# A change to a kernel

A Trainium2 kernel in raw Bass. Each change is traced through the code before it is run; then its result is given, and at the end why.

## The inputs

From the reference program:

~~~python
kernel_name = 'mk_adaln_ffn_d2_seqx_r8_6ee376'
~~~

The reference program's inputs, by name, type and shape:

~~~text
x: float32 [32, 128, 128]
fside_BxS_0: float32 [32, 128]
cond_1024: float32 [32, 128]
L0_cond_coeffs: float32 [3, 3, 3]
L0_ffn_Wg: float32 [128, 8]
L0_ffn_bg: float32 [8]
L0_ffn_W1: float32 [8, 128, 256]
L0_ffn_b1: float32 [8, 256]
L0_ffn_W2: float32 [8, 256, 128]
L0_ffn_b2: float32 [8, 128]
L1_cond_Wx: float32 [128, 128]
L1_cond_Wh: float32 [128, 128]
L1_cond_b: float32 [128]
L1_ffn_ln_scale: float32 [128]
L1_ffn_ln_bias: float32 [128]
L1_ffn_gate_w: float32 [8, 128]
L1_ffn_Wg: float32 [8, 128, 256]
L1_ffn_Wu: float32 [8, 128, 256]
L1_ffn_Wd: float32 [8, 256, 128]
L1_ffn_sWg: float32 [128, 256]
L1_ffn_sWu: float32 [128, 256]
L1_ffn_sWd: float32 [256, 128]
~~~

## The kernel

This version passes the check below. Parts that the changes do not touch are left out, as marked.

~~~python
from contextlib import ExitStack
import concourse.bass as bass
from concourse import mybir
ALU = mybir.AluOpType
ACT = mybir.ActivationFunctionType
F32 = mybir.dt.float32
F32R = mybir.dt.float32r
I32 = mybir.dt.int32
U32 = mybir.dt.uint32
AX_X = mybir.AxisListType.X
P = 128
B, T, D = 32, 128, 128
E, HID, TOPK = 8, 256, 2
NC = HID // P
STEPS = 16
BLK = STEPS * B
TOK = T * B
NB = TOK // BLK
NT = BLK // P
GROUP = 2
NG, GT = NB // GROUP, GROUP * NT
# ... lines 22 to 27 left out
SLOTS = TOPK * TOK // P + E
PAD_ROWS = E * REGION
PAD_DEST = 1.0e6
ROWS_RING, OUT_RING = 12, 4
# ... lines 32 to 38 left out
for _name, _size in (("ident", P), ("tri", P), ("ones", P), ("center", P), ("ramp", E), ("region", E), ("ids", GT * TOPK),
                     ("dest", SLOTS), ("full", TOK // P), ("upto", E * E), ("slot", SLOTS), ("power", NT), ("pad", ROW)):
# ... lines 41 to 51 stand in the diff
    return (s % 4) * P + (s // 4) * B
# ... lines 53 to 59 stand in the diff
        self.eng, self.sem, self.base, self.n = eng, sem, 0, 0
    def __call__(self, ins):
        self.n += 1
        ins.then_inc(self.sem, 1)
        self.eng.wait_ge(self.sem, self.base + self.n)
    def at(self, base):
        self.base, self.n = base, 0
# ... lines 67 to 84 left out
def build(nc, consts, x, fside_BxS_0, cond_1024, L0_cond_coeffs, L0_ffn_Wg, L0_ffn_bg, L0_ffn_W1, L0_ffn_b1,
# ... lines 86 to 89 left out
    with ExitStack() as ctx:
        def sb(name, shape, dt=F32):
            return ctx.enter_context(nc.sbuf_tensor(name, shape, dt))
        def sem(name):
            return ctx.enter_context(nc.semaphore(name))
        def by_layer(name):
            return [sem(f"{name}{k}") for k in range(2)]
        def carve(buf, *shapes):
            at = 0
            for shape in shapes:
# ... lines 100 to 102 left out
                part, at = buf[:, at:at + size], at + size
                if len(shape) == 2:
                    part = part.rearrange("p (a b) -> p a b", a=shape[0])
                elif len(shape) == 4:
                    part = part.rearrange("p (a b c d) -> p a b c d", a=shape[0], b=shape[1], c=shape[2])
                yield part
        banks = ctx.enter_context(nc.psum_tensor("banks", [P, 8, BLK], F32))
# ... lines 110 to 113 left out
        pair_ps, acc, rnn_ps = banks[:, 0:2, :], banks[:, 2:4, :], banks[:, 5:7, :]
# ... lines 115 to 124 left out
        wx, wh = sb("wx", [P, P]), sb("wh", [P, P])
        wgate0, gate_b0 = sb("wgate0", [P, E]), sb("gate_b0", [P, E])
        gate_b1, wgate1, wgate1c = sb("gate_b1", [P, E]), sb("wgate1", [P, E]), sb("wgate1c", [P, E])
        prow, pcol, lnb_tile = sb("prow", [P, P]), sb("pcol", [P, P]), sb("lnb_tile", [P, P])
# ... lines 129 to 133 left out
        hT, base = sb("hT", [P, (NB + 1) * BLK]), sb("base", [P, NB, BLK])
        parts_buf = sb("parts", [P, NB * TOPK * BLK])
        parts = parts_buf.rearrange("p (n k t) -> p n k t", n=NB, k=TOPK)
# ... lines 137 to 139 left out
        xr, x1r, x1T = (stream[:, k * BLK:(k + 1) * BLK] for k in range(3))
# ... lines 141 to 143 left out
        hrow1, silu_out, gated, state_at = carve(first_w, (2, NT, TOPK, ROW), (2, BLK), (2, BLK), (1, BLK))
        in_hi, in_lo = sb("in_hi", [P, 2 * BLK], F32R), sb("in_lo", [P, 2 * BLK], F32R)
        state_tile = state_at[:, 0, :]
        rt = {k: sb("rt_" + k, [P, GT, E]) for k in ("logit", "score", "one1", "d2", "two", "mask", "rank", "pick0", "pick1")}
# ... lines 148 to 153 stand in the diff
        tiles_of = GT, NT
        ids = [sb(f"ids{k}", [P, tiles_of[k], TOPK]) for k in range(2)]
        poss = [[sb(f"pos{k}{q}", [P, tiles_of[k], TOPK], U32) for q in range(2)] for k in range(2)]
        pos_f = sb("pos_f", [P, GT, TOPK])
# ... lines 158 to 169 left out
        (cleared, scond_ready, sfac_ready, params_turned, pcol_copied, pcol_ready, shared_cast, shared_split, gate1_ready, gate1_taken) = [
            sem(s) for s in ("cleared", "scond_ready", "sfac_ready", "params_turned", "pcol_copied", "pcol_ready", "shared_cast",
                             "shared_split", "gate1_ready", "gate1_taken")]
        (x_turned, x_copied, poly_ready, poly_taken, z_ready, z_turned, z_copied, logits_ready) = [
            sem(s) for s in ("x_turned", "x_copied", "poly_ready", "poly_taken", "z_ready", "z_turned", "z_copied", "logits_ready")]
        rank_ready, rank_taken = by_layer("rank_ready"), by_layer("rank_taken")
# ... lines 176 to 181 stand in the diff
                             "b_free", "var_ready", "rstd_ready")]
        (q_cast, q_split, pair_ready, silu_done, prod_done, down1_done, base_done, wgu_cast, wgu_split, high_ready, slot_silu) = [
            sem(s) for s in ("q_cast", "q_split", "pair_ready", "silu_done", "prod_done", "down1_done", "base_done",
# ... lines 185 to 188 left out
        one_added, summed = sem("one_added"), sem("summed")
        rows_in = [[sem(f"rows_in{k}{s}") for s in range(ROWS_RING)] for k in range(2)]
        results_out = [[sem(f"results_out{k}{s}") for s in range(OUT_RING)] for k in range(2)]
        parts1_in = [sem(f"parts1_in{n}") for n in range(NB)]
# ... lines 193 to 208 left out
        def _(sp):
# ... lines 210 to 272 left out
            sp.dma_start(parts[:, 0, :, :], result_rows[0][0]).then_inc(parts0_in, 16)
            with sp.Fori(1, NB) as n:
                sp.wait_ge(parts0_in, 16 * n)
                sp.dma_start(parts[:, bass.ds(n, 1), :, :].squeeze(1), result_rows[0][bass.ds(n, 1)].squeeze(0)).then_inc(parts0_in, 16)
            finish_regions(1)
            sp.wait_ge(q_split, NB)
            slot_rows(1)
            for n in range(NB):
                sp.dma_start(parts[:, n, :, :], result_rows[1][n]).then_inc(parts1_in[n], 16)
            sp.wait_ge(y_out, NB * 16)
        @block.gpsimd
        def _(pool):
# ... lines 285 to 294 left out
            def scatter(layer, n, q, rows_written, at_least, middle=lambda: None):
                pool.wait_ge(rows_written, at_least)
                pool.wait_ge(pos_ready[layer], n + 1)
                pool.sem_inc(scatter_go, 1)
# ... lines 299 to 304 stand in the diff
            def inv_std(n):
                pool.wait_ge(var_ready, n + 1)
                pool.tensor_tensor(rstd[:, :], var[:, :], const["power"], ALU.pow).then_inc(rstd_ready, 1)
            def add_one(n):
                pool.wait_ge(parts0_in, 16 * (n + 1))
                pool.tensor_tensor(parts[:, n, 0, :], base[:, n, :], parts[:, n, 0, :], ALU.add).then_inc(one_added, 1)
            def scatter_results(layer):
                with pool.Fori(0, SLOTS // UNROLL) as it:
                    for s in range(UNROLL):
                        pool.wait_ge(y_ready[layer], it * UNROLL + s + 1)
                        pool.sem_inc(scatter_go, 1)
                        out_slot = s % OUT_RING
                        pool.indirect_dma_start(results[layer], bass.IndirectOffsetOnAxis(ap=y_dest[:, out_slot:out_slot + 1], axis=0),
                                                y_row[:, out_slot, :], None).then_inc(results_out[layer][out_slot], 16)
# ... lines 319 to 321 left out
                    factor(n, c)
            for g in range(NG):
# ... lines 324 to 335 stand in the diff
        def _(act):
# ... lines 337 to 342 stand in the diff
                    act.wait_ge(z_ready, n - 1)
                nc.scalar.copy(xT[:, n % 2, :], turn_x_ps).then_inc(x_copied, 1)
            def copy_z(n):
                g, half = divmod(n, GROUP)
                act.wait_ge(z_turned, n + 1)
                if g >= 2 and half == 0:
                    act.wait_ge(scattered[0][g % 2], 16 * GT * TOPK * (g // 2))
                src = bank_c.rearrange("p (t d) -> p t d", t=NT)
                for k in range(TOPK):
                    ins = nc.scalar.copy(hrow0[:, g % 2, half * NT:(half + 1) * NT, k, 0:D], src)
                ins.then_inc(z_copied, 1)
            def router_tanh(layer, n):
                act.wait_ge(d_ready[layer], n + 1)
                part = slice(0, tiles_of[layer])
                nc.scalar.activation(rt["th"][:, part, :], rt["d"][:, part, :], ACT.Tanh,
                                     scale=0.5 / (TEMP if layer == 0 else 1.0)).then_inc(th_ready[layer], 1)
# ... lines 359 to 366 left out
            def gelu(j, s, first):
# ... lines 368 to 370 left out
                nc.scalar.activation(act_row[:, s % 2, :], silu_row[:, s % 2, :], ACT.Gelu).then_inc(slot_act[0], 1)
# ... lines 372 to 384 left out
            def tanh_step(n, p, s):
                act.wait_ge(rnn_ready, STEPS * n + s + 1)
                nc.scalar.activation(hT[:, hcols(n, step_col(s), B)], rnn_ps[:, p, step_col(s):step_col(s) + B],
                                     ACT.Tanh, bias=pcol[:, ROW_CB:ROW_CB + 1]).then_inc(h_done, 1)
            def copy_x1(n):
                act.wait_ge(x1_turned, n + 1)
                nc.scalar.copy(x1T, bank_c).then_inc(x1_copied, 1)
            def keep_base(n):
                act.wait_ge(x1_ready, n + 1)
                nc.scalar.copy(base[:, bass.ds(n, 1), :].squeeze(1), x1r).then_inc(base_kept, 1)
            def copy_state(n):
                act.wait_ge(h_done, STEPS * (n + 1) + 1)
                if has(n, 1):
                    act.wait_ge(b_ready, b_use(n - 1) + 2)
                nc.scalar.copy(state_tile, hT[:, hcols(n)]).then_inc(state_copied, 1)
            def cast_state(n, p):
                act.wait_ge(h_done, STEPS * (n + 1) + 1)
                if has(n, 2):
                    act.wait_ge(pair_ready, NC * (n - 1))
                nc.scalar.copy(in_hi[:, half(p)], hT[:, hcols(n)]).then_inc(q_cast, 1)
            def copy_rows(n, p, k):
                if k == 0:
                    act.wait_ge(b_ready, b_use(n) + 1)
                    if has(n, 2):
                        act.wait_ge(scattered[1][p], 16 * NT * TOPK // 2 * (n - p))
                ins = nc.scalar.copy(hrow1[:, p, :, k, 0:D], bank_b.rearrange("p (t d) -> p t d", t=NT))
                if k == TOPK - 1:
                    ins.then_inc(b_free, 1)
            def silu(n, c):
                w = NC * n + c
                act.wait_ge(pair_ready, w + 1)
                if has(n, 1):
# ... lines 417 to 426 stand in the diff
                        if s == CAST_AT:
                            cast_state(i - 1, 1 - p)
                        if s in COPY_ROWS_AT:
# ... lines 430 to 432 left out
                        if s == ROUTER_TANH_AT:
                            router_tanh(1, i - 1)
                    if ahead:
                        if s == COPY_X1_AT:
# ... lines 437 to 442 stand in the diff
                    act.wait_ge(up_ready[1], j - 1)
                nc.scalar.copy(state_hi[:, s % 2, :], turned_ps[:, s % 2, 0:P]).then_inc(high_ready, 1)
            def slot_silu_of(j, s, first):
# ... lines 446 to 448 left out
                nc.scalar.activation(silu_row[:, s % 2, :], up_ps[:, s % 2, 0:HID], ACT.Silu).then_inc(slot_silu, 1)
# ... lines 450 to 458 left out
            nc.scalar.copy(pcol[:, :], param_ps[:, 0:P]).then_inc(pcol_copied, 1)
# ... lines 460 to 463 left out
            for g in range(NG):
# ... lines 465 to 475 left out
                    act.wait_ge(wgu_in, 32)
# ... lines 477 to 482 stand in the diff
            with act.Fori(1, SLOTS // UNROLL - 1) as it:
                slots0(it)
# ... lines 485 to 493 stand in the diff
            with act.Fori(1, SLOTS // UNROLL - 1) as it:
                slots1(it)
            slots1(SLOTS // UNROLL - 1, last=True)
            copy_act(1, SLOTS - 1, UNROLL - 1, False)
            for n in range(NB):
                act.wait_ge(summed, n + 1)
                act.dma_start(y_rows[n], base[:, n, :]).then_inc(y_out, 16)
        @block.vector
        def _(dve):
# ... lines 503 to 538 left out
            def variance1(n, p):
                dve.wait_ge(b_free, b_use(n) + 1)
                for t in range(NT):
                    ins = dve.bn_stats(stats[:, t, :], hrow1[:, p, t, 0, 0:D])
                link(ins)
                for t in range(NT):
                    ins = dve.bn_aggr(moments[:, t, :], stats[:, t, :])
                link(ins)
                dve.tensor_scalar(var[:, :], moments[:, :, 1:2].squeeze(2), LN_EPS, None, ALU.add).then_inc(var_ready, 1)
            def logits1(n):
                use = b_use(n) + 1
                dve.wait_ge(b_ready, use + 1)
                dve.wait_ge(rstd_ready, n + 1)
                logit = rt["logit"][:, 0:NT, :]
                dve.tensor_tensor(logit, bank_b[:, 0:NT * E].rearrange("p (t e) -> p t e", e=E),
                                  per_tile(rstd, NT), ALU.mult).then_inc(b_free, 1)
                dve.wait_ge(b_free, use + 1)
                link(dve.tensor_tensor(logit, logit, per_expert(gate_b1, NT), ALU.add))
            def choose(layer, n):
# ... lines 558 to 573 left out
                dve.tensor_tensor(rt["mask"][:, 0:tiles, :], one1, two, ALU.add).then_inc(chosen_ready[layer], 1)
            def gates(layer, n, q):
# ... lines 576 to 584 left out
                link(dve.tensor_reduce(rs["sum"][:, 0:tiles], rt["e"][:, 0:tiles, 0:E], AX_X, ALU.add))
# ... lines 586 to 588 left out
                if has(n, 2):
                    dve.wait_ge(scattered[layer][q], 16 * tiles * TOPK // 2 * (n - q))
                dve.tensor_copy(hrow[:, :, 0, D:D + 1].squeeze(2), rs["inv"][:, 0:tiles])
                dve.tensor_tensor(hrow[:, :, 1, D:D + 1].squeeze(2), e2, rs["inv"][:, 0:tiles], ALU.mult)
# ... lines 593 to 604 stand in the diff
                    ins = dve.tensor_tensor(picks[k][:, 0:tiles, :], rank, rt[chosen][:, 0:tiles, :], ALU.mult)
                link(ins)
                if not (isinstance(n, int) and n == (NG, NB)[layer] - 1):
                    dve.tensor_tensor(choices[layer][:, :], choices[layer][:, :], new_choices[:, :], ALU.add)
                for k in range(TOPK):
# ... lines 610 to 621 stand in the diff
                                       const["full"].unsqueeze(1).to_broadcast(by_full), ALU.is_gt))
                link(dve.tensor_reduce(blocks[:, :], filled[:, :, :], AX_X, ALU.add))
# ... lines 624 to 629 stand in the diff
                link(dve.tensor_tensor(passed[:, :, :], passed[:, :, :], blocks[:, :].unsqueeze(1).to_broadcast(by_slot), ALU.mult))
                link(dve.tensor_reduce(starts[:, :], passed[:, :, :], AX_X, ALU.add))
                link(dve.tensor_tensor(starts[:, :], const["slot"], starts[:, :], ALU.subtract))
                link(dve.tensor_scalar(slot_row[:, :], slot_e[:, :], float(REGION), None, ALU.mult))
                link(dve.scalar_tensor_tensor(out=slot_row[:, :], in0=starts[:, :], scalar=float(P), in1=slot_row[:, :],
                                              op0=ALU.mult, op1=ALU.add))
                link(dve.tensor_scalar(slot_row[:, :], slot_row[:, :], float(PAD_ROWS), None, ALU.min))
                link(dve.tensor_scalar(slot_e[:, :], slot_e[:, :], float(E - 1), None, ALU.min))
                dve.tensor_copy(table[:, TABLE_LEAD:ROWS_AT_COL], slot_e)
                dve.tensor_copy(table[:, ROWS_AT_COL:PADS_AT_COL], slot_row).then_inc(table_ready[layer], 1)
            def add_bias(j, s, e, first):
# ... lines 641 to 643 left out
                dve.tensor_tensor(silu_row[:, s % 2, :], up_ps[:, s % 2, 0:HID], b1[:, bass.ds(e * HID, HID)], ALU.add).then_inc(biased, 1)
            def gate_result(layer, it, s, e=None):
# ... lines 646 to 648 left out
                if has(it, 1) or s >= OUT_RING:
                    dve.wait_ge(results_out[layer][out_slot], 16 * (it * (UNROLL // OUT_RING) + s // OUT_RING))
# ... lines 651 to 657 left out
            def slots0(it, first=False, last=False):
                experts = table_values(dve, 0, it * UNROLL, UNROLL + DOWN_LAG[0], E - 1)
                for s in range(UNROLL):
                    add_bias(it * UNROLL + s, s, experts[s + DOWN_LAG[0]], first)
                    if s >= DOWN_LAG[0]:
                        gate_result(0, it, s - DOWN_LAG[0], experts[s])
                    elif not first:
# ... lines 665 to 671 stand in the diff
                at = bass.ds(n, 1)
                dve.tensor_tensor(x1r, parts[:, at, 0:1, :].squeeze(2).squeeze(1), parts[:, at, 1:2, :].squeeze(2).squeeze(1), ALU.add).then_inc(x1_ready, 1)
            def split_state(n, p):
                dve.wait_ge(q_cast, n + 1)
                dve.tensor_tensor(in_lo[:, half(p)], hT[:, hcols(n)], in_hi[:, half(p)].bitcast(F32), ALU.subtract).then_inc(q_split, 1)
            def multiply(n, c):
                w = NC * n + c
                dve.wait_ge(silu_done, w + 1)
                if has(n, 1):
                    dve.wait_ge(down1_done, w - 1)
                dve.tensor_tensor(gated[:, c, :], silu_out[:, c, :], pair_ps[:, 1, :], ALU.mult).then_inc(prod_done, 1)
            def add_shared(n, p):
                dve.wait_ge(down1_done, NC * (n + 1))
                dve.wait_ge(base_kept, n + 1)
# ... lines 686 to 700 stand in the diff
                    logits1(i - 1)
# ... lines 702 to 707 stand in the diff
                    dve.wait_ge(up_ready[1], j - 1)
                dve.tensor_tensor(state_lo[:, s % 2, :], turned_ps[:, s % 2, 0:P], state_hi[:, s % 2, :].bitcast(F32),
# ... lines 710 to 726 left out
            def add_parts(n):
                dve.wait_ge(parts1_in[n], 16)
                link(dve.tensor_tensor(base[:, n, :], base[:, n, :], parts[:, n, 0, :], ALU.add))
                dve.tensor_tensor(base[:, n, :], base[:, n, :], parts[:, n, 1, :], ALU.add).then_inc(summed, 1)
# ... lines 731 to 743 left out
            for g in range(3):
                ins = dve.tensor_copy(delta[32 * g:32 * g + 32, :], const_sb[32 * g:32 * g + 32, 32 * g:32 * g + 32])
            ins.then_inc(scond_ready, 1)
# ... lines 747 to 750 left out
            dve.tensor_copy(hT[:, step_col(STEPS - 1):step_col(STEPS - 1) + B], pcol[:, ROW_H0:ROW_H0 + B]).then_inc(h_done, 1)
            dve.tensor_scalar(wgate1[:, :], pcol[:, ROW_GATE:ROW_GATE + E], pcol[:, ROW_LNS:ROW_LNS + 1], None, ALU.mult)
            dve.tensor_scalar(lnb_tile[:, :], const["ones"], pcol[:, ROW_LNB:ROW_LNB + 1], None, ALU.mult).then_inc(pcol_ready, 1)
# ... lines 754 to 756 left out
            for g in range(NG):
# ... lines 758 to 763 left out
                    factors(n)
                gates(0, g, g % 2)
# ... lines 766 to 771 stand in the diff
            dve.tensor_copy(wgate1c[:, :], gate1_ps[:, E:2 * E]).then_inc(gate1_taken, 1)
            dve.wait_ge(shared_cast, 1)
            dve.tensor_tensor(sw_lo[:, :], sw_raw[:, 0:2 * HID], sw_hi[:, :].bitcast(F32), ALU.subtract).then_inc(shared_split, 1)
# ... lines 775 to 787 left out
            link.at(start + per * (SLOTS // UNROLL - 1) - DOWN_LAG[0])
            experts = slots0(SLOTS // UNROLL - 1, last=True)
            for s in range(UNROLL - DOWN_LAG[0], UNROLL):
# ... lines 791 to 799 stand in the diff
            with dve.Fori(1, SLOTS // UNROLL - 1) as it:
                slots1(it)
            slots1(SLOTS // UNROLL - 1, last=True)
# ... lines 803 to 807 left out
        def _(pe):
            def mm(dst, w, v, start=True, stop=True, **kw):
                return nc.tensor.matmul(dst, w, v, start=start, stop=stop, **kw)
            def turn(bank, tiles, ready):
                for t, tile in enumerate(tiles):
                    ins = nc.tensor.transpose(bank[:, t * P:(t + 1) * P], tile, ident)
                ins.then_inc(ready, 1)
# ... lines 815 to 819 left out
            def polynomial(n):
                for c in (2, 1, 0):
# ... lines 822 to 826 left out
                    mm(poly_ps[k % len(poly_ps)], xpow[:, :], sfac[:, c, :]).then_inc(poly_ready, 1)
            def rows_and_logits(n):
# ... lines 829 to 834 left out
                for t in range(NT):
                    at = (n % GROUP * NT + t) * E
                    ins = mm(logit_ps[:, at:at + E], z[:, t * P:(t + 1) * P], wgate0[:, :])
                ins.then_inc(logits_ready, 1)
            def ranks(layer, n, parts_of=(0, 1)):
                tiles = tiles_of[layer]
                dst = rank_ps[layer][:, 0:tiles * E]
                mask = rt["mask"][:, 0:tiles, :].rearrange("p t e -> p (t e)")
                if 0 in parts_of:
                    pe.wait_ge(chosen_ready[layer], n + 1)
                    if has(n, 1):
                        pe.wait_ge(rank_taken[layer], n)
                    if layer:
                        pe.wait_ge(x1_copied, min(n + 3, NB) if isinstance(n, int) else n + 3)
                    mm(dst, const["tri"], mask, stop=False, skip_group_check=True)
                    mm(dst.rearrange("p (t e) -> p t e", e=E), const["ones"], choices[layer][:, :].unsqueeze(1).to_broadcast([P, tiles, E]),
                       start=False, stop=False, skip_group_check=True)
                if 1 in parts_of:
                    for t in range(1, tiles):
                        ins = mm(dst[:, t * E:], const["ones"], mask[:, 0:(tiles - t) * E], start=False, stop=(t == tiles - 1), skip_group_check=True)
                    ins.then_inc(rank_ready[layer], 1)
            def count(layer):
                tiles = tiles_of[layer]
                for t in range(tiles):
                    mm(count_ps[layer], const["ones"], rt["mask"][:, t, :], start=(t == 0), stop=False, skip_group_check=True)
                mm(count_ps[layer], const["ones"], choices[layer][:, :], start=False, skip_group_check=True).then_inc(counted[layer], 1)
# ... lines 861 to 885 left out
            def slot_down(layer, j, s, e, first):
# ... lines 887 to 890 left out
                for c in range(NC):
                    ins = mm(result_ps[:, s % 2, 0:D], act_col[:, s % 2, c * P:(c + 1) * P],
# ... lines 893 to 919 left out
            def turn_back(n):
                pe.wait_ge(x1_ready, n + 1)
                if has(n, 1):
                    pe.wait_ge(x1_copied, n)
# ... lines 924 to 934 stand in the diff
                mm(rnn_ps[:, p, step_col(s):step_col(s) + B], wh[:, :], prev, start=False, stop=True,
                   skip_group_check=True).then_inc(rnn_ready, 1)
            def state_rows(n):
                pe.wait_ge(state_copied, n + 1)
# ... lines 939 to 949 stand in the diff
                if has(n, 1) or c:
                    pe.wait_ge((silu_done, prod_done)[part], w)
                dst = pair_ps[:, part, :]
                mm(dst, shared(sw_hi, part, c), in_hi[:, half(p)], stop=False)
                mm(dst, shared(sw_hi, part, c), in_lo[:, half(p)], start=False, stop=False)
                ins = mm(dst, shared(sw_lo, part, c), in_hi[:, half(p)], start=False)
                if part:
                    ins.then_inc(pair_ready, 1)
            def down1(n, p, c, tiles):
                w = NC * n + c
                if c == 0 and tiles[0] == 0 and has(n, 2):
                    pe.wait_ge(base_done, n - 1)
                pe.wait_ge(prod_done, w + 1)
                for t in tiles:
                    tile = slice(t * P, (t + 1) * P)
                    ins = mm(acc[:, p, tile], gated[:, c, tile], shared(sw_raw, 2, c), start=(c == 0 and t == 0),
# ... lines 966 to 989 stand in the diff
                            if s in DOWN_AT[c]:
                                k = DOWN_AT[c].index(s)
                                down1(i - 1, 1 - p, c, (2 * k, 2 * k + 1))
# ... lines 993 to 1000 stand in the diff
            nc.tensor.transpose(param_ps[:, 0:P], prow[:, :], ident).then_inc(params_turned, 1)
# ... lines 1002 to 1021 left out
            mm(gate1_ps[:, 0:E], lnb_tile[:, :], pcol[:, ROW_GATE:ROW_GATE + E])
            mm(gate1_ps[:, E:2 * E], const["center"], wgate1[:, :]).then_inc(gate1_ready, 1)
            pe.wait_ge(rank_taken[0], NG)
# ... lines 1025 to 1047 stand in the diff
          "L1_ffn_gate_w", "L1_ffn_Wg", "L1_ffn_Wu", "L1_ffn_Wd", "L1_ffn_sWg", "L1_ffn_sWu", "L1_ffn_sWd")
def kernel(**inputs):
# ... lines 1050 to 1061 left out
~~~

## The check

Each version is built for the chip and then run in the instruction-level simulator with its race detector on. The run must end, and the outputs must be finite and agree with the reference within bounds. A version can fail by a data race, a semaphore race, a deadlock, NaN or inf, wrong values, a read of memory that it has not written, or a refusal by the build. The simulator fills memory that was never written with NaN and refuses most reads of bytes that still belong to an earlier tile.

## Change 1, to the kernel above

~~~diff
--- before.py
+++ after.py
@@ -41,11 +41,12 @@
     CONSTS[_name] = slice(sum(s.stop - s.start for s in CONSTS.values()),
                           sum(s.stop - s.start for s in CONSTS.values()) + _size)
 CONST_COLS = CONSTS["pad"].stop
-RANKS_AT = 0, 1
-STATE_AT, CAST_AT, ROWS_AT, COPY_ROWS_AT, LOGIT1_AT, ROUTER_TANH_AT = 0, 1, 2, (3, 4), 6, 11
+RANKS_AT, LAST_RANKS_AT = (0, 1), (14, 15)
+STATE_AT, CAST_AT, ROWS_AT, COPY_ROWS_AT, LOGIT1_AT, ROUTER_TANH_AT = 0, 1, 2, (3, 4), (6, 7), 11
 PAIR_AT, SILU_AT, DOWN_AT = ((4, 5), (8, 9)), (6, 10), ((10, 11), (14, 15))
-FILL = {s: 2 for s in range(STEPS)}, {0: 1, 3: 1}
-TURN_X1_AT, COPY_X1_AT, KEEP_AT, XP_AT = 7, 8, 9, 13
+TURN_X1_AT, COPY_X1_AT, KEEP_AT, XP_AT = 3, 5, 7, (12, 13)
+FILL = [{s: 2 for s in range(STEPS) if s not in (TURN_X1_AT, *XP_AT)}, {0: 2, 1: 2}] + (NB - 3) * [{}] + [{3: 2, 12: 2, 13: 2}]
+GAP_FILL, ROUTER_FILL = (14, 12, 12), 16
 def b_use(n):
     return 2 * n
 def step_col(s):
@@ -53,7 +54,7 @@
 def has(i, first):
     return not isinstance(i, int) or i >= first
 def stream_loop(body):
-    for i in range(NB + 1):
+    for i in range(NB):
         body(i, i % 2)
 class Chain:
     def __init__(self, eng, sem):
@@ -148,6 +149,7 @@
         rt.update({k: sb("rt_" + k, [P, GT, E + 1]) for k in ("d", "th", "num", "den", "e")})
         rs = {k: sb("rs_" + k, [P, GT]) for k in ("m1", "s1", "s2", "sum", "top", "den", "inv")}
         picks = rt["pick0"], rt["pick1"]
+        unused = sb("unused", [P, 1])
         stats, moments = sb("stats", [P, NT, 6]), sb("moments", [P, NT, 2])
         var, rstd = sb("var", [P, NT]), sb("rstd", [P, NT])
         hrows = [hrow0, hrow1]
@@ -176,6 +178,7 @@
         d_ready, th_ready, chosen_ready, gates_ready, pos_ready, counted, ends_ready, table_ready, pads_done = [
             by_layer(s) for s in ("d_ready", "th_ready", "chosen_ready", "gates_ready", "pos_ready", "counted", "ends_ready",
                                   "table_ready", "pads_done")]
+        nearly_sent = by_layer("nearly_sent")
         scattered = [[sem(f"scattered{k}{q}") for q in range(2)] for k in range(2)]
         (x1_ready, x1_turned, x1_copied, base_kept, rnn_ready, h_done, state_copied, b_ready, b_free, var_ready, rstd_ready) = [
             sem(s) for s in ("x1_ready", "x1_turned", "x1_copied", "base_kept", "rnn_ready", "h_done", "state_copied", "b_ready",
@@ -299,6 +302,8 @@
                 for t in range(tiles_of[layer]):
                     if t == 1:
                         middle()
+                    if t == tiles_of[layer] - 1 and n == (NG, NB)[layer] - 1:
+                        pool.sem_inc(nearly_sent[layer], 1)
                     for k in range(TOPK):
                         pool.indirect_dma_start(regions[layer], bass.IndirectOffsetOnAxis(ap=poss[layer][q][:, t, k:k + 1], axis=0),
                                                 hrows[layer][:, q, t, k, :], None).then_inc(scattered[layer][q], 16)
@@ -324,12 +329,12 @@
                 scatter(0, g, g % 2, z_copied, GROUP * (g + 1))
             scatter_results(0)
             pool.wait_ge(base_in, 4 * 16)
-            for n in range(3):
+            for n in range(1, 4):
                 add_one(n)
             inv_std(0)
             for n in range(NB):
-                if n + 3 < NB:
-                    add_one(n + 3)
+                if n + 4 < NB:
+                    add_one(n + 4)
                 scatter(1, n, n % 2, b_free, b_use(n) + 1, lambda: inv_std(n + 1) if n + 1 < NB else None)
             scatter_results(1)
         @block.scalar
@@ -337,6 +342,8 @@
             act.dma_start(coef[:, :], L0_cond_coeffs.rearrange("a b c -> a (b c)").unsqueeze(1).to_broadcast([3, B, 9])).then_inc(cond_in, 16)
             act.dma_start(ypow[:, 0, :], cond_1024.unsqueeze(0).to_broadcast([3, B, T])).then_inc(cond_in, 16)
             act.dma_start(xpow[B:3 * B, :], fside_BxS_0.unsqueeze(0).to_broadcast([2, B, D])).then_inc(cond_in, 16)
+            def load_tables(function):
+                nc.scalar.activation(unused[:, :], pcol[:, 0:1], function)
             def copy_x(n):
                 act.wait_ge(x_turned, n + 1)
                 if n >= 2:
@@ -417,10 +424,9 @@
                     act.wait_ge(prod_done, w - 1)
                 nc.scalar.activation(silu_out[:, c, :], pair_ps[:, 0, :], ACT.Silu).then_inc(silu_done, 1)
             def stream_body(i, p):
-                before, ahead, steps = has(i, 1), not (isinstance(i, int) and i + 1 >= NB), not (isinstance(i, int) and i >= NB)
+                before, ahead = i > 0, i + 1 < NB
                 for s in range(STEPS):
-                    if steps:
-                        tanh_step(i, p, s)
+                    tanh_step(i, p, s)
                     if before:
                         if s == STATE_AT:
                             copy_state(i - 1)
@@ -437,6 +443,14 @@
                             copy_x1(i + 1)
                         if s == KEEP_AT:
                             keep_base(i + 1)
+            def last_block(n, p):
+                copy_state(n)
+                cast_state(n, p)
+                for k in range(TOPK):
+                    copy_rows(n, p, k)
+                silu(n, 0)
+                router_tanh(1, n)
+                silu(n, 1)
             def round_turned(j, s, first):
                 act.wait_ge(turned[1], j + 1)
                 if not (first and s < 2):
@@ -477,6 +491,7 @@
                 if g >= NG // 2:
                     for e in range(E // 2 * (g - NG // 2), E // 2 * (g - NG // 2 + 1)):
                         cast_wgu(e)
+            load_tables(ACT.Gelu)
             copy_turned0(0, 0, True)
             copy_turned0(1, 1, True)
             slots0(0, first=True)
@@ -485,9 +500,11 @@
             slots0(SLOTS // UNROLL - 1, last=True)
             copy_act(0, SLOTS - 2, UNROLL - 2, False)
             copy_act(0, SLOTS - 1, UNROLL - 1, False)
+            load_tables(ACT.Silu)
             copy_x1(0)
             keep_base(0)
             stream_loop(stream_body)
+            last_block(NB - 1, (NB - 1) % 2)
             round_turned(0, 0, True)
             round_turned(1, 1, True)
             slots1(0, first=True)
@@ -593,12 +610,13 @@
                 link(dve.tensor_copy(hrow[:, :, :, D + 1:D + 2].squeeze(3), ids[layer][:, :, :]))
                 dve.tensor_scalar(ids[layer][:, :, :], ids[layer][:, :, :], float(tiles * P), None, ALU.add).then_inc(gates_ready[layer], 1)
                 dve.wait_ge(gates_ready[layer], n + 1)
-            def positions(layer, n, q):
+            def positions(layer, n, q, between=lambda: None):
                 tiles = tiles_of[layer]
                 rank = rt["rank"][:, 0:tiles, :]
                 dve.wait_ge(rank_ready[layer], n + 1)
                 dve.tensor_tensor(rank, rank_ps[layer][:, 0:tiles * E].rearrange("p (t e) -> p t e", e=E),
                                   per_expert(const["region"], tiles), ALU.add).then_inc(rank_taken[layer], 1)
+                between()
                 link(dve.tensor_reduce(new_choices[:, :], rt["mask"][:, 0:tiles, :].rearrange("p t e -> p e t"), AX_X, ALU.add))
                 dve.wait_ge(rank_taken[layer], n + 1)
                 for k, chosen in enumerate(("one1", "two")):
@@ -610,12 +628,13 @@
                     ins = dve.tensor_reduce(pos_f[:, 0:tiles, k:k + 1].squeeze(2), picks[k][:, 0:tiles, :], AX_X, ALU.add)
                 link(ins)
                 dve.tensor_copy(poss[layer][q][:, :, :], pos_f[:, 0:tiles, :]).then_inc(pos_ready[layer], 1)
-            def make_table(layer):
+            def find_ends(layer):
                 dve.wait_ge(counted[layer], 1)
                 link(dve.tensor_copy(counts[:, :], count_ps[layer]))
                 link(dve.tensor_tensor(ends[:, :], counts[:, :], const["region"], ALU.add))
                 dve.tensor_copy(tables[layer][:, PADS_AT_COL:], ends[:, :]).then_inc(ends_ready[layer], 1)
                 dve.wait_ge(ends_ready[layer], 1)
+            def make_table(layer, middle=lambda: None):
                 by_full, by_slot = [P, E, TOK // P], [P, SLOTS, E]
                 table = tables[layer]
                 link(dve.tensor_tensor(filled[:, :, :], counts[:, :].unsqueeze(2).to_broadcast(by_full),
@@ -624,6 +643,7 @@
                 link(dve.tensor_tensor(upto_v[:, :, :], blocks[:, :].unsqueeze(1).to_broadcast([P, E, E]),
                                        const["upto"].rearrange("p (a b) -> p a b", a=E), ALU.mult))
                 link(dve.tensor_reduce(ends[:, :], upto_v[:, :, :], AX_X, ALU.add))
+                middle()
                 link(dve.tensor_tensor(passed[:, :, :], const["slot"].unsqueeze(2).to_broadcast(by_slot),
                                        ends[:, :].unsqueeze(1).to_broadcast(by_slot), ALU.is_ge))
                 link(dve.tensor_reduce(slot_e[:, :], passed[:, :, :], AX_X, ALU.add))
@@ -665,7 +685,12 @@
                         gate_result(0, it - 1, UNROLL - DOWN_LAG[0] + s, experts[s])
                 return experts
             def sum_x1(n):
-                dve.wait_ge(one_added, n + 1)
+                if n == 0:
+                    dve.wait_ge(base_in, 4 * 16)
+                    dve.wait_ge(parts0_in, 16)
+                    link(dve.tensor_tensor(parts[:, 0, 0, :], base[:, 0, :], parts[:, 0, 0, :], ALU.add))
+                else:
+                    dve.wait_ge(one_added, n)
                 if has(n, 1):
                     dve.wait_ge(x1_turned, n)
                     dve.wait_ge(base_kept, n)
@@ -686,15 +711,15 @@
                 block_rows = base[:, bass.ds(n, 1), :].squeeze(1)
                 dve.tensor_tensor(block_rows, acc[:, p, :], block_rows, ALU.add).then_inc(base_done, 1)
             def stream_body(i, p):
-                before, ahead = has(i, 1), not (isinstance(i, int) and i + 1 >= NB)
-                if has(i, 2):
+                before, ahead = i > 0, i + 1 < NB
+                if i >= 2:
                     add_shared(i - 2, p)
                 if ahead:
                     sum_x1(i + 1)
-                if before:
+                if i >= 2:
+                    positions(1, i - 2, p, lambda: split_state(i - 1, 1 - p))
+                elif before:
                     split_state(i - 1, 1 - p)
-                if has(i, 2):
-                    positions(1, i - 2, p)
                 if before:
                     variance1(i - 1, 1 - p)
                     multiply(i - 1, 0)
@@ -702,6 +727,19 @@
                     choose(1, i - 1)
                     multiply(i - 1, 1)
                     gates(1, i - 1, 1 - p)
+                if not ahead:
+                    positions(1, i - 1, 1 - p, lambda: split_state(i, p))
+            def last_block(n, p):
+                variance1(n, p)
+                logits1(n)
+                choose(1, n)
+                gates(1, n, p)
+                positions(1, n, p)
+                multiply(n, 0)
+                find_ends(1)
+                add_shared(n - 1, 1 - p)
+                make_table(1, lambda: multiply(n, 1))
+                add_shared(n, p)
             def split_turned(j, s, first):
                 dve.wait_ge(high_ready, j + 1)
                 if not (first and s < 2):
@@ -766,6 +804,7 @@
                 positions(0, g, g % 2)
                 for n in nexts:
                     condition(n)
+            find_ends(0)
             make_table(0)
             dve.wait_ge(gate1_ready, 1)
             dve.tensor_copy(gate_b1[:, :], gate1_ps[:, 0:E])
@@ -791,9 +830,7 @@
                 gate_result(0, SLOTS // UNROLL - 1, s, experts[s + DOWN_LAG[0]])
             sum_x1(0)
             stream_loop(stream_body)
-            positions(1, NB - 1, (NB - 1) % 2)
-            make_table(1)
-            add_shared(NB - 1, (NB - 1) % 2)
+            last_block(NB - 1, (NB - 1) % 2)
             split_turned(0, 0, True)
             split_turned(1, 1, True)
             slots1(0, first=True)
@@ -924,11 +961,13 @@
                 if has(n, 3):
                     pe.wait_ge(rank_taken[1], n - 2)
                 turn(bank_c, [x1r[:, t * P:(t + 1) * P] for t in range(NT)], x1_turned)
-            def rnn_input(n, p):
-                pe.wait_ge(x1_copied, n + 1)
-                if has(n, 2):
-                    pe.wait_ge(h_done, STEPS * (n - 1) + 1)
-                mm(rnn_ps[:, p, :], wx[:, :], x1T, stop=False, skip_group_check=True)
+            def rnn_input(n, p, k):
+                if k == 0:
+                    pe.wait_ge(x1_copied, n + 1)
+                    if has(n, 2):
+                        pe.wait_ge(h_done, STEPS * (n - 1) + 1)
+                cols = slice(k * BLK // 2, (k + 1) * BLK // 2)
+                mm(rnn_ps[:, p, cols], wx[:, :], x1T[:, cols], start=(k == 0), stop=False, skip_group_check=True)
             def rnn_step(n, p, s):
                 pe.wait_ge(h_done, STEPS * n + s + 1)
                 prev = hT[:, hcols(n, step_col(s - 1), B)] if s else hT[:, hcols(n - 1, step_col(STEPS - 1), B)]
@@ -939,11 +978,13 @@
                 if has(n, 1):
                     pe.wait_ge(b_free, b_use(n))
                 turn(bank_b, [state_tile[:, t * P:(t + 1) * P] for t in range(NT)], b_ready)
-            def logits1(n):
-                pe.wait_ge(b_free, b_use(n) + 1)
-                for t in range(NT):
+            def logits1(n, tiles):
+                if tiles[0] == 0:
+                    pe.wait_ge(b_free, b_use(n) + 1)
+                for t in tiles:
                     ins = mm(bank_b[:, t * E:(t + 1) * E], state_tile[:, t * P:(t + 1) * P], wgate1c[:, :])
-                ins.then_inc(b_ready, 1)
+                if tiles[-1] == NT - 1:
+                    ins.then_inc(b_ready, 1)
             def pair(n, p, c, part):
                 w = NC * n + c
                 pe.wait_ge(q_split, n + 1)
@@ -966,24 +1007,26 @@
                              stop=(c == NC - 1), skip_group_check=True)
                 if tiles[-1] == NT - 1:
                     ins.then_inc(down1_done, 1)
-            def keep_warm(i):
-                if i > 1:
-                    pe.wait_ge(silu_done, NC * (i - 1))
+            def keep_warm(units=0):
+                if units > 0:
+                    pe.wait_ge(silu_done, units)
                 mm(pair_ps[:, 0, :], sw_hi[:, 0:P], sw_hi[:, :])
             def stream_body(i, p):
-                before, ahead, steps = has(i, 1), not (isinstance(i, int) and i + 1 >= NB), not (isinstance(i, int) and i >= NB)
+                before, ahead = i > 0, i + 1 < NB
                 for s in range(STEPS):
-                    if steps:
-                        rnn_step(i, p, s)
-                        for _ in range(FILL[0 if i == 0 else 1].get(s, 0)):
-                            keep_warm(i)
-                    if has(i, 2) and s in RANKS_AT:
+                    rnn_step(i, p, s)
+                    for _ in range(FILL[i].get(s, 0)):
+                        keep_warm(NC * (i - 1) + sum(s > at for at in SILU_AT))
+                    if i >= 2 and s in RANKS_AT:
                         ranks(1, i - 2, (RANKS_AT.index(s),))
+                    if not ahead and s in LAST_RANKS_AT:
+                        ranks(1, i - 1, (LAST_RANKS_AT.index(s),))
                     if before:
                         if s == ROWS_AT:
                             state_rows(i - 1)
-                        if s == LOGIT1_AT:
-                            logits1(i - 1)
+                        if s in LOGIT1_AT:
+                            k = LOGIT1_AT.index(s)
+                            logits1(i - 1, (2 * k, 2 * k + 1))
                         for c in range(NC):
                             if s in PAIR_AT[c]:
                                 pair(i - 1, 1 - p, c, PAIR_AT[c].index(s))
@@ -993,8 +1036,21 @@
                     if ahead:
                         if s == TURN_X1_AT:
                             turn_back(i + 1)
-                        if s == XP_AT:
-                            rnn_input(i + 1, 1 - p)
+                        if s in XP_AT:
+                            rnn_input(i + 1, 1 - p, XP_AT.index(s))
+            def last_block(n, p):
+                state_rows(n)
+                pair(n, p, 0, 0)
+                logits1(n, range(NT))
+                pair(n, p, 0, 1)
+                for _ in range(ROUTER_FILL):
+                    keep_warm(NC * n + 1)
+                ranks(1, n)
+                count(1)
+                for part in range(2):
+                    pair(n, p, 1, part)
+                for c in range(NC):
+                    down1(n, p, c, range(NT))
             pe.wait_ge(consts_in, 16)
             turn_x(0)
             pe.wait_ge(params_in, 5 * 16)
@@ -1025,23 +1081,34 @@
             pe.wait_ge(table_ready[0], 1)
             pe.wait_ge(w1_in, 16)
             pe.wait_ge(w2_in, 32)
+            pe.wait_ge(shared_split, 1)
+            pe.wait_ge(nearly_sent[0], 1)
+            for _ in range(GAP_FILL[0]):
+                keep_warm()
             all_slots(0)
             pe.wait_ge(y_ready[0], SLOTS)
             pe.wait_ge(rnn_w_in, 32)
             pe.wait_ge(shared_in, 48)
             pe.wait_ge(shared_split, 1)
             pe.wait_ge(gate1_taken, 1)
+            for landed in results_out[0]:
+                pe.wait_ge(landed, 16 * SLOTS // OUT_RING)
+            for _ in range(GAP_FILL[1]):
+                keep_warm()
             turn_back(0)
-            rnn_input(0, 0)
+            for k in range(2):
+                rnn_input(0, 0, k)
             stream_loop(stream_body)
-            ranks(1, NB - 1)
-            count(1)
+            last_block(NB - 1, (NB - 1) % 2)
             pe.wait_ge(b_free, b_use(NB))
             pe.wait_ge(rank_taken[1], NB)
             pe.wait_ge(base_done, NB)
             pe.wait_ge(table_ready[1], 1)
             pe.wait_ge(wgu_split, E)
             pe.wait_ge(wd_in, 32)
+            pe.wait_ge(nearly_sent[1], 1)
+            for _ in range(GAP_FILL[2]):
+                keep_warm()
             all_slots(1)
 INPUTS = ("x", "fside_BxS_0", "cond_1024", "L0_cond_coeffs", "L0_ffn_Wg", "L0_ffn_bg", "L0_ffn_W1", "L0_ffn_b1",
           "L0_ffn_W2", "L0_ffn_b2", "L1_cond_Wx", "L1_cond_Wh", "L1_cond_b", "L1_ffn_ln_scale", "L1_ffn_ln_bias",
~~~

### Trace

1. Inventory, in diff order.
- Constants: `RANKS_AT`, `LAST_RANKS_AT`, a split `LOGIT1_AT`, earlier x1 steps, split `XP_AT`, `FILL`, `GAP_FILL`, `ROUTER_FILL`.
- `stream_loop`: 8 bodies instead of 9.
- New SBUF `unused` [P,1]; new semaphores `nearly_sent` ×2.
- Pool: `sem_inc(nearly_sent)`; `add_one` starts at block 1.
- ACT: `load_tables`; `last_block`.
- DVE: `between` hook in `positions`; `find_ends` split from `make_table`; `sum_x1(0)` adds on DVE; `last_block`.
- PE: halved `rnn_input` and `logits1`; more `keep_warm` into bank 0; `last_block`; waits before both slot phases and before the stream.

2. Sizes. NB = 4096/512 = 8, NT = 4, NG = 4, SLOTS = 72. `FILL` has 1+1+5+1 = 8 entries for i = 0..7, so no index overruns. `unused` adds 4 bytes per partition before padding.

3. Does `add_one` counting still match? Pool gives one increment for each of blocks 1..7, and `sum_x1(n)` waits `one_added` ≥ n, so block 1 waits 1 and block 7 waits 7. Block 0 waits `base_in` 64 and `parts0_in` 16, then links its add before x1r is formed. SP issues parts DMA 1 only after `parts0_in` ≥ 16, so value 16 can only mean DMA 0 landed. This closes.

4. Bank of `rnn_ps`. Half 0 has start=True and clears the written-bits of the whole 2 KiB bank. Half 1 has start=False on columns 256..511, whose bits are now clear, so it overwrites (the Trainium skill, PSUM page). Between s=12 and s=13 only `rnn_step(i, p, 13)` runs, in the other bank. Stale values cannot be added. x1T is rewritten by `copy_x1(n+1)` only after a later `turn_back` on PE, behind both halves.

5. Bank_c sharing. `turn_back` now stands at s=3. In body i it handles n=i+1 and waits `rank_taken[1]` ≥ i-1, which is blocks 0..i-2, exactly those ranked at s=0,1. Body 4: waits 3; `positions(1,2)` supplies it before its `between`. `x1_ready` 6 comes from `sum_x1(5)`, ahead of positions on DVE. `ranks` in body 4 waits `x1_copied` 5, given in body 3 at s=5. In body 7, `ranks(1,6)` at s=14 waits chosen 7, taken 6, copied 8. DVE gives taken 6 in `positions(1,5)` and chosen 7 in `choose(1,6)`. No cycle.

6. Bank 0 and `keep_warm`. Body 0: units at most 0, and no silu reader exists yet. Body 1, s=0,1: units 0, likewise. Body 7, s=3: waits 12, meaning the silus of blocks 0..5. At s=12,13: waits 14, and ACT issued the silus at 6 and 10. In `last_block` it waits 15 = silu(7,0), after which bank 0 has no reader before `pair(7,1,0)`, itself waiting 15. Closed.

7. Does the first gap fill overwrite `gate1_ps` before DVE has copied it? `table_ready[0]` comes before those copies. The added `pe.wait_ge(shared_split, 1)` follows `gate1_taken` on DVE, and the copies are complete by then. It also covers sw_hi, since DVE reads sw_hi for that subtraction. The second fill follows `y_ready` 72 and `results_out` 16*72//4 = 288 = 18 DMAs per ring slot. The third follows `base_done` 8. `nearly_sent` gets its one increment at n=3,t=7 and at n=7,t=3, ahead of the final sends.

8. Tail by hand, block 7, p=1. DVE in body 7: `positions(1,6)` waits `rank_ready` 7 (PE s=15), increments taken 7, then `split_state(7)` waits `q_cast` 8. ACT reaches `cast_state(7)` after its steps: `copy_state` needs `b_ready` 14 (logits of block 6 at s=7), and the cast needs `pair_ready` 12. PE `state_rows(7)` needs state_copied 8 and b_free 14; `pair(7,0,0)` needs q_split 8; `logits1` needs b_free 15 from `copy_rows`, which needs scattered 384 = blocks 1,3,5 at 128 each. Pool block 5 needs pos_ready 6 and, for `inv_std(6)`, variance of block 6; both come earlier.

9. Continuing. `pair(7,0,1)` gives pair_ready 15, ACT silu gives 15, the tanh follows, and DVE choose gives 8. PE ranks and counts, then `pair(7,1,1)` needs prod_done 15, from `multiply(7,0)` after `positions(1,7)`, whose rank_ready 8 is already issued. silu(7,1) gives 16, `multiply(7,1)` gives prod_done 16, down1 gives 16, `add_shared(7)` ends. `down1(7)` into acc bank 3 needs base_done 6, given by `add_shared(5)` in body 7. The moved `add_shared(6)` reads bank 2. The cycle suspected between `make_table` and `multiply` does not exist, because `counted` precedes the second pair on PE.

10. Are choices and mask stable? `count(1)` reads choices after chosen_ready 8, a DVE increment behind the add in `positions(1,6)`; block 7 skips its add. Mask is not rewritten. The table needs no block-7 position update.

11. Lost ordering. The old count ran after all pairs and down1; now `find_ends` reads `count_ps[1]` while PE writes banks 0, 1 and 3. The bank of `count_ps` and the homes of `passed` and the layer-1 row ring are in left-out lines. Printed lines show SP waiting `q_split` 8 before `slot_rows(1)`, and that still covers the last hT read. PE waits `base_done` and `table_ready[1]` before slots. No overlap is shown.

12. `load_tables` reads pcol, written earlier by ACT. DVE consumed pcol before its layer-0 router work, and ACT's router tanh waits on DVE's `d_ready`, so the write is complete. `unused` is never read. Split `logits1` writes disjoint columns and increments once, after tile 3.

13. Forecast. No printed line gives a fault. The riskiest new access is the first gap fill in bank 0, closed by `shared_split`; next is `find_ends(1)` beside the late pairs, with an unprinted bank. A pass is expected, with a bank conflict as the residual risk.

Verdict before the run: it passes the check (chance of passing: 80 in 100).

### Result

The version passed the check.

## Why change 1 passed

A near version failed with a semaphore race:

~~~text
SemaphoreRace: PE (I-5761) waits for semaphore $157 scattered01 >= 464, which can be met by Pool (I-881) (incremented it to 272), Pool (I-884) (incremented it to 288), Pool (I-887) (incremented it to 304), Pool (I-890) (incremented it to 320), Pool (I-893) (incremented it to 336), Pool (I-896) (incremented it to 352), Pool (I-899) (incremented it to 368), Pool (I-902) (incremented it to 384), Pool (I-905) (incremented it to 400), Pool (I-908) (incremented it to 416), Pool (I-911) (incremented it to 432), Pool (I-914) (incremented it to 448), Pool (I-917) (incremented it to 464) and also by Pool (I-890) (incremented it to 320), Pool (I-893) (incremented it to 336), Pool (I-896) (incremented i [cut]
~~~

From that version to this one (the hunks that bear on the fault; 19 others are left out):

~~~diff
--- before.py
+++ after.py
@@ -178,4 +179,5 @@
             by_layer(s) for s in ("d_ready", "th_ready", "chosen_ready", "gates_ready", "pos_ready", "counted", "ends_ready",
                                   "table_ready", "pads_done")]
+        nearly_sent = by_layer("nearly_sent")
         scattered = [[sem(f"scattered{k}{q}") for q in range(2)] for k in range(2)]
         (x1_ready, x1_turned, x1_copied, base_kept, rnn_ready, h_done, state_copied, b_ready, b_free, var_ready, rstd_ready) = [
@@ -301,4 +303,6 @@
                     if t == 1:
                         middle()
+                    if t == tiles_of[layer] - 1 and n == (NG, NB)[layer] - 1:
+                        pool.sem_inc(nearly_sent[layer], 1)
                     for k in range(TOPK):
                         pool.indirect_dma_start(regions[layer], bass.IndirectOffsetOnAxis(ap=poss[layer][q][:, t, k:k + 1], axis=0),
@@ -1070,5 +1083,5 @@
             pe.wait_ge(w2_in, 32)
             pe.wait_ge(shared_split, 1)
-            pe.wait_ge(scattered[0][1], 16 * (TOK // P * TOPK // 2 - 3))
+            pe.wait_ge(nearly_sent[0], 1)
             for _ in range(GAP_FILL[0]):
                 keep_warm()
@@ -1093,5 +1107,5 @@
             pe.wait_ge(wgu_split, E)
             pe.wait_ge(wd_in, 32)
-            pe.wait_ge(scattered[1][1], 16 * (TOK // P * TOPK // 2 - 3))
+            pe.wait_ge(nearly_sent[1], 1)
             for _ in range(GAP_FILL[2]):
                 keep_warm()
~~~

The riskiest additions are the PE waits that time the warm-up matmuls late in each layer's scatter. `nearly_sent[layer]` gets a single increment, from the Pool `sem_inc` under `t == tiles_of[layer] - 1 and n == (NG, NB)[layer] - 1`, so `wait_ge(nearly_sent[0], 1)` has only one way to be met.

The near version instead waited for `scattered[0][1]` at 16 × (32 × 2 // 2 − 3) = 464. Groups 1 and 3 each send 8 × 2 = 16 DMAs on it. The first 16 bring 256, and the last 16 end at 512. The value 464 needs any 13 of group 3's 16, which are in flight together. The message lists one set of 13 from I-881 to I-917 and a second that starts at I-890; it is cut, but its remainder likely includes the last three. The rule comes from the message, and the Trainium skill's page on DMA agrees: with DMAs sharing a semaphore, an intermediate value does not tell which data landed. `scattered[1][1]` had the same form; its failure is not run.

`nearly_sent` promises no landed data, and `keep_warm` needs none: it reads `sw_hi` and writes `pair_ps[:, 0, :]`. `shared_split` orders the first fill after the cast of `sw_hi`. By that reading the near fault would not corrupt a chip's result; this is not run.

The trace in hindsight. The forecast was right. Step 7 decided it: one increment of `nearly_sent` per layer, at n=3, t=7 and n=7, t=3, and a full count of 288 = 18 × 16 on each `results_out` semaphore. Steps 3, 5, 6, 8 and 9 recount correctly, among them seven `one_added` increments, `scattered` 384 and `silu_done` 15. Step 11 rested on left-out lines for the bank of `count_ps` and the homes of `passed` and the row ring; step 7 did not have the printed bank of `gate1_ps`. The pass settles both doubts for the simulator. The trace did not state why a partial `scattered` count would have failed.

To carry over. When a change adds a wait used only for timing, check that its value is met by one fixed set of increments; a partial count over several DMAs in flight on one semaphore is not.
